# A change to a kernel

A Trainium2 kernel in raw Bass. Each change is traced through the code before it is run; then its result is given, and at the end why.

## The inputs

From the reference program:

~~~python
kernel_name = 'mk_dlrm_tower_d1_rec_r8_a4b44a'
~~~

The reference program's inputs, by name, type and shape:

~~~text
dense_ctx: float32 [512, 16]
ids: int32 [512, 32]
tbl_0: float32 [1000, 16]
tbl_1: float32 [12500, 16]
tbl_2: float32 [1250, 16]
tbl_3: float32 [12500, 16]
tbl_4: float32 [12500, 16]
tbl_5: float32 [1000, 16]
tbl_6: float32 [1250, 16]
tbl_7: float32 [1000, 16]
tbl_8: float32 [125000, 16]
tbl_9: float32 [125000, 16]
tbl_10: float32 [12500, 16]
tbl_11: float32 [12500, 16]
tbl_12: float32 [125000, 16]
tbl_13: float32 [1250, 16]
tbl_14: float32 [1250, 16]
tbl_15: float32 [12500, 16]
tbl_16: float32 [125000, 16]
tbl_17: float32 [1250, 16]
tbl_18: float32 [12500, 16]
tbl_19: float32 [12500, 16]
tbl_20: float32 [1250, 16]
tbl_21: float32 [1250, 16]
tbl_22: float32 [1000, 16]
tbl_23: float32 [1000, 16]
tbl_24: float32 [1250, 16]
tbl_25: float32 [12500, 16]
tbl_26: float32 [1000, 16]
tbl_27: float32 [1250, 16]
tbl_28: float32 [125000, 16]
tbl_29: float32 [1000, 16]
tbl_30: float32 [1000, 16]
tbl_31: float32 [12500, 16]
W_top1: float32 [272, 512]
b_top1: float32 [512]
W_top2: float32 [512, 256]
b_top2: float32 [256]
W_top3: float32 [256, 1]
L0_rec_W0: float32 [128, 1024]
L0_rec_b0: float32 [128]
L0_rec_W1: float32 [128, 2048]
L0_rec_b1: float32 [128]
L0_rec_W2: float32 [128, 2048]
L0_rec_b2: float32 [128]
~~~

## The kernel

This version passes the check below.

~~~python
from contextlib import ExitStack
import concourse.bass as bass
from concourse import mybir
F32 = mybir.dt.float32
F32R = mybir.dt.float32r
I32 = mybir.dt.int32
ALU = mybir.AluOpType
ACT = mybir.ActivationFunctionType
AX_X = mybir.AxisListType.X
P = 128
FIELDS = 32
EMB = 16
HALF = 64
COLS = 512
SAMPLES = COLS // EMB
QUARTER = P // FIELDS
LOOKUPS = SAMPLES // QUARTER
PAIR_TILES = FIELDS // 2 // QUARTER
REST = 3 * FIELDS
CROSS_TILES = FIELDS * HALF // P
UNIT = 2
UNITS = CROSS_TILES // UNIT
UNITS0 = PAIR_TILES // UNIT
SPLIT = {1: "pool", 3: "pool", 5: "dve", 6: "dve"}
SPLITS = len(SPLIT)
PLAINS = UNITS - SPLITS
PLAIN_RING = 4
SPLIT_RING = 4
LAG = 2
LOW_LAG = 1
XREP_PARTS = 4
ROT_DMAS = 2 * QUARTER + REST // FIELDS
TOP_DMAS = 7
CHUNK_SPLITS = 2 * SPLITS
CHUNK_PLAINS = 2 * PLAINS + UNITS0
assert 2 * CHUNK_SPLITS % SPLIT_RING == 0 and 2 * CHUNK_PLAINS % PLAIN_RING == 0
def fixed(c, value):
    return isinstance(c, int) and c == value
def cin_tower(nc, ids, offsets, table, w0a, w0b, w0_rest, w1, w2, biases, dense,
              top1, top1_bias, top2, top2_bias, top3, out):
    chunks = ids.shape[1] // LOOKUPS
    batch = chunks * SAMPLES
    hidden1 = top1.shape[1]
    hidden2 = top2.shape[2]
    tiles1 = hidden1 // P
    tiles2 = hidden2 // P
    assert chunks % 2 == 0 and chunks >= 6 and batch <= COLS
    assert tiles1 <= 4 and tiles2 <= 2
    x0_dram = nc.dram_tensor("x0_rows", (chunks, 2 * FIELDS, COLS), F32, kind="Internal").ap()
    with ExitStack() as ctx:
        def sb(name, shape, dt=F32):
            return ctx.enter_context(nc.sbuf_tensor(name, shape, dt))
        def bank(name):
            return ctx.enter_context(nc.psum_tensor(name, [P, COLS], F32))
        def sem(name):
            return ctx.enter_context(nc.semaphore(name))
        idx_local = sb("idx_local", [P, chunks * LOOKUPS], I32)
        idx_offset = sb("idx_offset", [P, LOOKUPS], I32)
        idx = sb("idx", [P, 2, LOOKUPS], I32)
        gathered = sb("gathered", [P, 2, LOOKUPS * EMB])
        rot = sb("rot", [P, PAIR_TILES + 2, COLS])
        xrep = sb("xrep", [P, 2, CROSS_TILES, COLS])
        z_plain = sb("z_plain", [P, PLAIN_RING, UNIT, COLS])
        z_whole = sb("z_whole", [P, SPLIT_RING, UNIT, COLS])
        z_high = sb("z_high", [P, SPLIT_RING, UNIT, COLS], F32R)
        z_low = sb("z_low", [P, SPLIT_RING, UNIT, COLS], F32R)
        rest_whole = sb("rest_whole", [REST, COLS])
        rest_parts = sb("rest_parts", [REST, COLS], F32R)
        kept01 = sb("kept01", [P, 2, COLS])
        kept2 = sb("kept2", [P, COLS])
        w0_sb = sb("w0_sb", [P, PAIR_TILES, P])
        w0b_sb = sb("w0b_sb", [P, PAIR_TILES, P])
        w_sb = [None, sb("w1_sb", [P, CROSS_TILES, P]), sb("w2_sb", [P, CROSS_TILES, P])]
        w_high = [None] + [sb(f"w{i}_high", [P, SPLITS, UNIT, P], F32R) for i in (1, 2)]
        w_low = [None] + [sb(f"w{i}_low", [P, SPLITS, UNIT, P], F32R) for i in (1, 2)]
        w_rest = sb("w_rest", [REST, P])
        w_rest_parts = sb("w_rest_parts", [REST, P], F32R)
        bias_sb = sb("bias_sb", [P, 3])
        sums01 = sb("sums01", [P, batch])
        sums2 = sb("sums2", [P, batch])
        top1_bias_sb = sb("top1_bias_sb", [P, tiles1])
        top2_bias_sb = sb("top2_bias_sb", [P, tiles2])
        top3_sb = sb("top3_sb", [P, tiles2])
        out_sb = sb("out_sb", [1, batch])
        spare = z_whole[:].rearrange("p r u n -> p (r u n)")
        top1_sb = spare[:, 0:2 * hidden1].rearrange("p (t n) -> p t n", t=2)
        top1d_sb = spare[0:EMB, 2 * hidden1:3 * hidden1]
        top2_sb = spare[:, 3 * hidden1:3 * hidden1 + tiles1 * hidden2].rearrange("p (t n) -> p t n", t=tiles1)
        dense_at = 3 * hidden1 + tiles1 * hidden2
        dense_sb = spare[0:EMB, dense_at:dense_at + batch]
        assert dense_at + batch <= SPLIT_RING * UNIT * COLS
        hid1 = z_plain[:].rearrange("p r u n -> p (r u) n")[:, 0:tiles1, 0:batch]
        hid2 = z_plain[:].rearrange("p r u n -> p (r u) n")[:, tiles1:tiles1 + tiles2, 0:batch]
        y = [bank("y0"), bank("y1"), bank("y2")]
        h = [bank("h0"), bank("h1")]
        mlp = [bank(f"mlp{i}") for i in range(3)] + [h[0]]
        ids_loaded = sem("ids_loaded")
        w0_loaded = sem("w0_loaded")
        w_loaded = [None, sem("w1_loaded"), sem("w2_loaded")]
        bias_loaded = sem("bias_loaded")
        top_loaded = sem("top_loaded")
        idx_ready = sem("idx_ready")
        pool_steps = sem("pool_steps")
        rows_gathered = [sem("rows_gathered_a"), sem("rows_gathered_b")]
        x0_stored = [sem("x0_stored_a"), sem("x0_stored_b")]
        rot_loaded = sem("rot_loaded")
        xrep_loaded = [[sem(f"xrep_loaded_{'ab'[u]}{q}") for q in range(XREP_PARTS)] for u in range(2)]
        w0_folded = sem("w0_folded")
        w_high_ready = sem("w_high_ready")
        w_low_ready = sem("w_low_ready")
        plain_made = sem("plain_made")
        plain_used = sem("plain_used")
        whole_made = sem("whole_made")
        high_made = sem("high_made")
        low_made = {"dve": sem("low_made_dve"), "pool": sem("low_made_pool")}
        split_used = sem("split_used")
        rest_made = sem("rest_made")
        rest_high = sem("rest_high")
        rest_low = sem("rest_low")
        rest_used = sem("rest_used")
        h_ready = [sem("h0_ready"), sem("h1_ready")]
        kept_ready = [sem("kept0_ready"), sem("kept1_ready"), sem("kept2_ready")]
        kept01_summed = sem("kept01_summed")
        kept2_summed = sem("kept2_summed")
        hid1_acc = sem("hid1_acc")
        hid1_ready = sem("hid1_ready")
        hid2_acc = sem("hid2_acc")
        hid2_ready = sem("hid2_ready")
        score_acc = sem("score_acc")
        score_ready = sem("score_ready")
        out_stored = sem("out_stored")
        def plain0(c, k):
            return k if fixed(c, 0) else UNITS0 + CHUNK_PLAINS * (c - 1) + PLAINS + k
        def plain_number(layer, c, k):
            before = sum(1 for j in range(k) if j not in SPLIT)
            if layer == 2:
                before += PLAINS + (0 if fixed(c, chunks - 1) else UNITS0)
            return UNITS0 + CHUNK_PLAINS * c + before
        def split_number(layer, c, k):
            before = sum(1 for j in range(k) if j in SPLIT) + (SPLITS if layer == 2 else 0)
            return CHUNK_SPLITS * c + before
        def low_number(layer, c, k):
            same = [j for j in SPLIT if SPLIT[j] == SPLIT[k]]
            return 2 * len(same) * c + (len(same) if layer == 2 else 0) + sum(1 for j in same if j < k)
        def plain_slot(layer, u, c, k):
            at = k if layer == 0 and fixed(c, 0) else (
                plain0(u, k) if layer == 0 and u else
                plain0(2, k) if layer == 0 else plain_number(layer, c if fixed(c, chunks - 1) else u, k))
            return at % PLAIN_RING
        def split_slot(layer, u, k):
            return split_number(layer, u, k) % SPLIT_RING
        def over_chunks(eng, pair):
            pair(0, 1, True, False)
            with eng.Fori(1, chunks // 2 - 1) as i:
                pair(2 * i, i + 1, False, False)
            pair(chunks - 2, chunks // 2, False, True)
        block = ctx.enter_context(nc.Block())
        @block.sync
        def _(sp):
            sp.dma_start(idx_local[:], ids).then_inc(ids_loaded, 16)
            sp.dma_start(idx_offset[:], offsets).then_inc(ids_loaded, 16)
            sp.dma_start(w0_sb[:], w0a).then_inc(w0_loaded, 16)
            sp.dma_start(w0b_sb[:], w0b).then_inc(w0_loaded, 16)
            for part in range(3):
                sp.dma_start(w_rest[FIELDS * part:FIELDS * (part + 1), :], w0_rest).then_inc(w0_loaded, 16)
            sp.dma_start(bias_sb[:], biases).then_inc(bias_loaded, 16)
            sp.dma_start(w_sb[1][:], w1).then_inc(w_loaded[1], 16)
            sp.dma_start(w_sb[2][:], w2).then_inc(w_loaded[2], 16)
            def store_x0(c, u, n):
                sp.wait_ge(rows_gathered[u], 16 * LOOKUPS * n)
                rows = x0_dram[c].rearrange("(two f) (s n) -> two (f s) n", two=2, s=QUARTER)
                for copy in range(2):
                    sp.dma_start(rows[copy], gathered[:, u, :]).then_inc(x0_stored[u], 16)
            def load_rot(c, u, n, start):
                sp.wait_ge(x0_stored[u], 32 * n)
                if not start:
                    sp.wait_ge(rest_made, c)
                for k in range(QUARTER):
                    rows = slice(FIELDS * k, FIELDS * (k + 1))
                    sp.dma_start(rot[rows, 0, :], x0_dram[c][0:FIELDS, :]).then_inc(rot_loaded, 16)
                    win = x0_dram[c][k:k + FIELDS, :]
                    src = bass.AP(tensor=win.tensor, offset=win.offset,
                                  ap=[[COLS, FIELDS], [QUARTER * COLS, PAIR_TILES], [1, COLS]])
                    sp.dma_start(rot[rows, 1:1 + PAIR_TILES, :], src).then_inc(rot_loaded, 16)
                    if k < REST // FIELDS:
                        sp.dma_start(rot[rows, 1 + PAIR_TILES, :],
                                     x0_dram[c][FIELDS // 2:FIELDS // 2 + FIELDS, :]).then_inc(rot_loaded, 16)
            def load_xrep(c, u, n, first):
                if not first:
                    sp.wait_ge(plain_made, plain_number(2, c - 2, UNITS))
                    sp.wait_ge(whole_made, split_number(2, c - 2, UNITS))
                per = CROSS_TILES // XREP_PARTS
                for q in range(XREP_PARTS):
                    for half in range(2):
                        win = x0_dram[c][2 * per * q + half:2 * per * q + half + 1, :]
                        src = bass.AP(tensor=win.tensor, offset=win.offset,
                                      ap=[[0, HALF], [2 * COLS, per], [1, COLS]])
                        sp.dma_start(xrep[HALF * half:HALF * (half + 1), u, per * q:per * (q + 1), :],
                                     src).then_inc(xrep_loaded[u][q], 16)
            def pair(c, n, first, last):
                for u in range(2):
                    store_x0(c + u, u, n)
                    load_rot(c + u, u, n, first and u == 0)
                    load_xrep(c + u, u, n, first)
            over_chunks(sp, pair)
            sp.dma_start(top1_bias_sb[:], top1_bias).then_inc(top_loaded, 16)
            sp.dma_start(top2_bias_sb[:], top2_bias).then_inc(top_loaded, 16)
            sp.dma_start(top3_sb[:], top3).then_inc(top_loaded, 16)
            for who, s in low_made.items():
                sp.wait_ge(s, 2 * sum(1 for e in SPLIT.values() if e == who) * chunks)
            sp.dma_start(dense_sb, dense).then_inc(top_loaded, 16)
            sp.dma_start(top1_sb, top1[0:2 * P, :].rearrange("(t p) n -> p t n", t=2)).then_inc(top_loaded, 16)
            sp.dma_start(top1d_sb, top1[2 * P:2 * P + EMB, :]).then_inc(top_loaded, 16)
            sp.dma_start(top2_sb, top2).then_inc(top_loaded, 16)
            sp.wait_ge(score_ready, 1)
            sp.dma_start(out, out_sb[:]).then_inc(out_stored, 16)
            sp.wait_ge(out_stored, 16)
        def make_low(eng, ns, who, layer, c, u, k):
            slot = split_slot(layer, u, k)
            eng.wait_ge(high_made, split_number(layer, c, k) + 1)
            ns.tensor_tensor(out=z_low[:, slot, :, :], in0=z_whole[:, slot, :, :],
                             in1=z_high[:, slot, :, :].bitcast(F32),
                             op=ALU.subtract).then_inc(low_made[who], 1)
        @block.gpsimd
        def _(pool):
            def begin_gathers(c, u, n):
                if not fixed(n, 0):
                    pool.wait_ge(x0_stored[u], 32 * n)
                    pool.sem_inc(pool_steps, 1)
                pool.wait_ge(ids_loaded, 32)
                nc.gpsimd.tensor_tensor(out=idx[:, u, :],
                                        in0=idx_local[:, bass.ds(c * LOOKUPS, LOOKUPS)],
                                        in1=idx_offset[:], op=ALU.add).then_inc(idx_ready, 1)
                pool.wait_ge(idx_ready, c + 1)
                pool.sem_inc(pool_steps, 1)
            def gather(u, q):
                nc.gpsimd.indirect_dma_start(
                    out=gathered[:, u, q * EMB:(q + 1) * EMB], out_offset=None, in_=table,
                    in_offset=bass.IndirectOffsetOnAxis(ap=idx[:, u, q:q + 1], axis=0),
                ).then_inc(rows_gathered[u], 16)
            def pair(c0, n, first, last):
                for u in range(2):
                    c = c0 + u
                    if not last:
                        begin_gathers(c + 2, u, n)
                    for layer in (1, 2):
                        for k in [k for k in sorted(SPLIT) if SPLIT[k] == "pool"]:
                            make_low(pool, nc.gpsimd, "pool", layer, c, u, k)
                        if layer == 1 and not last:
                            for q in range(LOOKUPS):
                                gather(u, q)
            for u in range(2):
                begin_gathers(u, u, 0)
                for q in range(LOOKUPS):
                    gather(u, q)
            over_chunks(pool, pair)
        @block.vector
        def _(dve):
            dve.wait_ge(w0_loaded, 16 * 5)
            for lo, hi in ((FIELDS, HALF), (HALF, P)):
                nc.vector.tensor_tensor(out=w0_sb[lo:hi, 0, :], in0=w0_sb[lo:hi, 0, :],
                                        in1=w0b_sb[lo:hi, 0, :], op=ALU.add).then_inc(w0_folded, 1)
            nc.vector.tensor_tensor(out=w0_sb[:, 1:PAIR_TILES, :], in0=w0_sb[:, 1:PAIR_TILES, :],
                                    in1=w0b_sb[:, 1:, :], op=ALU.add).then_inc(w0_folded, 1)
            dve.wait_ge(w_high_ready, 1)
            nc.vector.tensor_tensor(out=w_rest_parts[2 * FIELDS:REST, :], in0=w_rest[2 * FIELDS:REST, :],
                                    in1=w_rest_parts[2 * FIELDS:REST, :].bitcast(F32),
                                    op=ALU.subtract).then_inc(w_low_ready, 1)
            for layer in (1, 2):
                for j, k in enumerate(sorted(SPLIT)):
                    dve.wait_ge(w_high_ready, 1 + (layer - 1) * SPLITS + j + 1)
                    nc.vector.tensor_tensor(out=w_low[layer][:, j, :, :],
                                            in0=w_sb[layer][:, UNIT * k:UNIT * (k + 1), :],
                                            in1=w_high[layer][:, j, :, :].bitcast(F32),
                                            op=ALU.subtract).then_inc(w_low_ready, 1)
            def make_layer0(c, u):
                dve.wait_ge(rot_loaded, 16 * ROT_DMAS * (c + 1))
                for k in range(UNITS0):
                    if not fixed(c, 0):
                        dve.wait_ge(plain_used, plain0(c, k) - PLAIN_RING + 1)
                    nc.vector.tensor_tensor(
                        out=z_plain[:, plain_slot(0, u, c, k), :, :],
                        in0=rot[:, 1 + UNIT * k:1 + UNIT * (k + 1), :],
                        in1=rot[:, 0:1, :].to_broadcast([P, UNIT, COLS]),
                        op=ALU.mult).then_inc(plain_made, 1)
                if not fixed(c, 0):
                    dve.wait_ge(rest_low, c)
                nc.vector.tensor_tensor(out=rest_whole[:], in0=rot[0:REST, 1 + PAIR_TILES, :],
                                        in1=rot[0:REST, 0, :], op=ALU.mult).then_inc(rest_made, 1)
            def make_rest_low(c):
                dve.wait_ge(rest_high, c + 1)
                rows = slice(FIELDS, 2 * FIELDS)
                nc.vector.tensor_tensor(out=rest_parts[rows, :], in0=rest_whole[rows, :],
                                        in1=rest_parts[rows, :].bitcast(F32),
                                        op=ALU.subtract).then_inc(rest_low, 1)
            def make_unit(layer, c, u, k, start):
                if k in SPLIT:
                    number = split_number(layer, c, k)
                    out, made = z_whole[:, split_slot(layer, u, k), :, :], whole_made
                    if not (start and number < SPLIT_RING):
                        l2, c2, k2 = earlier_split(layer, c, k)
                        dve.wait_ge(low_made[SPLIT[k2]], low_number(l2, c2, k2) + 1)
                else:
                    number = plain_number(layer, c, k)
                    out, made = z_plain[:, plain_slot(layer, u, c, k), :, :], plain_made
                    if not (start and number < PLAIN_RING):
                        dve.wait_ge(plain_used, number - PLAIN_RING + 1)
                nc.vector.tensor_tensor(
                    out=out, in0=xrep[:, u, UNIT * k:UNIT * (k + 1), :],
                    in1=h[layer - 1][:].unsqueeze(1).to_broadcast([P, UNIT, COLS]),
                    op=ALU.mult).then_inc(made, 1)
            def earlier_split(layer, c, k):
                order = [(layer_, k_) for layer_ in (1, 2) for k_ in sorted(SPLIT)]
                at = order.index((layer, k)) - SPLIT_RING
                back = 0
                while at < 0:
                    at += len(order)
                    back += 1
                return order[at][0], c - back, order[at][1]
            def sum_kept(c, u):
                cols = bass.ds(c * SAMPLES, SAMPLES)
                dve.wait_ge(kept_ready[0], c + 1)
                dve.wait_ge(kept_ready[1], c + 1)
                nc.vector.tensor_reduce(out=sums01[:, cols],
                                        in_=kept01[:, u, :].rearrange("p (s e) -> p s e", e=EMB),
                                        axis=AX_X, op=ALU.add).then_inc(kept01_summed, 1)
                dve.wait_ge(kept_ready[2], c + 1)
                nc.vector.tensor_reduce(out=sums2[:, cols], in_=kept2[:].rearrange("p (s e) -> p s e", e=EMB),
                                        axis=AX_X, op=ALU.add).then_inc(kept2_summed, 1)
            def make_layer(layer, c, u, n, start):
                dve.wait_ge(h_ready[layer - 1], 2 * (c + 1))
                due = []
                for k in range(UNITS):
                    if layer == 1 and k % (UNITS // XREP_PARTS) == 0:
                        q = k // (UNITS // XREP_PARTS)
                        dve.wait_ge(xrep_loaded[u][q], 32 * n)
                    make_unit(layer, c, u, k, start)
                    for j in [j for j in due if k - j >= LAG or k == UNITS - 1]:
                        make_low(dve, nc.vector, "dve", layer, c, u, j)
                        due.remove(j)
                    if SPLIT.get(k) == "dve":
                        due.append(k)
                assert not due
            def pair(c0, n, first, last):
                for u in range(2):
                    c = c0 + u
                    start = first and u == 0
                    end = last and u == 1
                    make_layer(1, c, u, n, start)
                    if not end:
                        make_layer0(c + 1, 1 - u)
                    if not start:
                        sum_kept(c - 1, 1 - u)
                    if not end:
                        make_rest_low(c + 1)
                    make_layer(2, c, u, n, False)
            make_layer0(0, 0)
            make_rest_low(0)
            over_chunks(dve, pair)
            sum_kept(chunks - 1, 1)
            dve.wait_ge(score_acc, 1)
            nc.vector.tensor_copy(out_sb[:], y[2][0:1, 0:batch]).then_inc(score_ready, 1)
        @block.tensor
        def _(pe):
            def layer0(c, u):
                if not fixed(c, 0):
                    pe.wait_ge(h_ready[0], 2 * c)
                    pe.wait_ge(kept_ready[0], c)
                for k in range(UNITS0):
                    pe.wait_ge(plain_made, plain0(c, k) + 1)
                    for t in range(UNIT):
                        last = nc.tensor.matmul(y[0][:], w0_sb[:, UNIT * k + t, :],
                                                z_plain[:, plain_slot(0, u, c, k), t, :],
                                                start=k + t == 0, stop=False)
                    last.then_inc(plain_used, 1)
                pe.wait_ge(rest_low, c + 1)
                nc.tensor.matmul(y[0][:], w_rest_parts[:], rest_parts[:],
                                 start=False, stop=True).then_inc(rest_used, 1)
            def low_product(layer, c, u, k):
                pe.wait_ge(low_made[SPLIT[k]], low_number(layer, c, k) + 1)
                slot = split_slot(layer, u, k)
                for t in range(UNIT):
                    last = nc.tensor.matmul(y[layer][:], w_high[layer][:, sorted(SPLIT).index(k), t, :],
                                            z_low[:, slot, t, :], start=False, stop=False)
                last.then_inc(split_used, 1)
            def cross(layer, c, u, start):
                if not start:
                    if layer == 1:
                        pe.wait_ge(h_ready[1], 2 * c)
                    pe.wait_ge(kept_ready[layer], c)
                due = []
                for k in range(UNITS):
                    if k in SPLIT:
                        pe.wait_ge(high_made, split_number(layer, c, k) + 1)
                        slot = split_slot(layer, u, k)
                        j = sorted(SPLIT).index(k)
                        for t in range(UNIT):
                            nc.tensor.matmul(y[layer][:], w_high[layer][:, j, t, :], z_high[:, slot, t, :],
                                             start=False, stop=False)
                            nc.tensor.matmul(y[layer][:], w_low[layer][:, j, t, :], z_high[:, slot, t, :],
                                             start=False, stop=False)
                    else:
                        pe.wait_ge(plain_made, plain_number(layer, c, k) + 1)
                        if k == UNITS - 1:
                            for j in due:
                                low_product(layer, c, u, j)
                            due = []
                        for t in range(UNIT):
                            last = nc.tensor.matmul(y[layer][:], w_sb[layer][:, UNIT * k + t, :],
                                                    z_plain[:, plain_slot(layer, u, c, k), t, :],
                                                    start=k + t == 0, stop=k == UNITS - 1 and t == UNIT - 1)
                        last.then_inc(plain_used, 1)
                    for j in [j for j in due if k - j >= LOW_LAG]:
                        low_product(layer, c, u, j)
                        due.remove(j)
                    if k in SPLIT:
                        due.append(k)
            def pair(c0, n, first, last):
                for u in range(2):
                    c = c0 + u
                    start = first and u == 0
                    cross(1, c, u, start)
                    if not (last and u == 1):
                        layer0(c + 1, 1 - u)
                    cross(2, c, u, start)
            pe.wait_ge(w0_folded, 3)
            pe.wait_ge(w_low_ready, 1)
            layer0(0, 0)
            pe.wait_ge(w_low_ready, 1 + 2 * SPLITS)
            over_chunks(pe, pair)
            pe.wait_ge(top_loaded, 16 * TOP_DMAS)
            pe.wait_ge(kept01_summed, chunks)
            pe.wait_ge(kept2_summed, chunks)
            for t in range(tiles1):
                cols = slice(P * t, P * (t + 1))
                nc.tensor.matmul(mlp[t][:, 0:batch], top1d_sb[:, cols], dense_sb, start=True, stop=False)
                nc.tensor.matmul(mlp[t][:, 0:batch], top1_sb[:, 0, cols], sums01[:], start=False, stop=False)
                nc.tensor.matmul(mlp[t][:, 0:batch], top1_sb[:, 1, cols], sums2[:],
                                 start=False, stop=True).then_inc(hid1_acc, 1)
            for t in range(tiles2):
                for k in range(tiles1):
                    pe.wait_ge(hid1_ready, k + 1)
                    last = nc.tensor.matmul(y[t][:, 0:batch], top2_sb[:, k, P * t:P * (t + 1)], hid1[:, k, :],
                                            start=k == 0, stop=k == tiles1 - 1)
                last.then_inc(hid2_acc, 1)
            for k in range(tiles2):
                pe.wait_ge(hid2_ready, k + 1)
                last = nc.tensor.matmul(y[2][0:1, 0:batch], top3_sb[:, k:k + 1], hid2[:, k, :],
                                        start=k == 0, stop=k == tiles2 - 1)
            last.then_inc(score_acc, 1)
        @block.scalar
        def _(act):
            def relu(dst, src, bias):
                return nc.scalar.activation(dst, src, ACT.Relu, bias=bias)
            def round_high(dst, src):
                return nc.scalar.activation(dst, src, ACT.Copy)
            def make_high(layer, c, u, k, start):
                act.wait_ge(whole_made, split_number(layer, c, k) + 1)
                if not (start and split_number(layer, c, k) < SPLIT_RING):
                    act.wait_ge(split_used, split_number(layer, c, k) - SPLIT_RING + 1)
                slot = split_slot(layer, u, k)
                round_high(z_high[:, slot, :, :], z_whole[:, slot, :, :]).then_inc(high_made, 1)
            def make_rest_high(c):
                act.wait_ge(rest_made, c + 1)
                if not fixed(c, 0):
                    act.wait_ge(rest_used, c)
                round_high(rest_parts[:], rest_whole[:]).then_inc(rest_high, 1)
            def evacuate(layer, c, u):
                if layer == 0:
                    act.wait_ge(rest_used, c + 1)
                else:
                    act.wait_ge(plain_used, plain_number(1, c, UNITS))
                up = slice(HALF, P)
                bias = bias_sb[up, layer:layer + 1]
                relu(h[layer][up, :], y[layer][up, :], bias).then_inc(h_ready[layer], 1)
                relu(h[layer][0:HALF, :], y[layer][up, :], bias).then_inc(h_ready[layer], 1)
                if layer == 0 and not (fixed(c, 0) or fixed(c, 1)):
                    act.wait_ge(kept01_summed, c - 1)
                relu(kept01[HALF * layer:HALF * (layer + 1), u, :], y[layer][0:HALF, :],
                     bias_sb[0:HALF, layer:layer + 1]).then_inc(kept_ready[layer], 1)
            def evacuate2(c):
                act.wait_ge(plain_used, plain_number(2, c, UNITS))
                if not fixed(c, 0):
                    act.wait_ge(kept2_summed, c)
                relu(kept2[:], y[2][:], bias_sb[:, 2:3]).then_inc(kept_ready[2], 1)
            def pair(c0, n, first, last):
                for u in range(2):
                    c = c0 + u
                    start = first and u == 0
                    end = last and u == 1
                    for j, k in enumerate(sorted(SPLIT)):
                        make_high(1, c, u, k, start)
                        if j == 1 and not start:
                            evacuate2(c - 1)
                    if not end:
                        make_rest_high(c + 1)
                    evacuate(1, c, u)
                    for j, k in enumerate(sorted(SPLIT)):
                        make_high(2, c, u, k, False)
                        if j == 1 and not end:
                            evacuate(0, c + 1, 1 - u)
            act.wait_ge(w0_loaded, 16 * 5)
            round_high(w_rest_parts[:], w_rest[:]).then_inc(w_high_ready, 1)
            for layer in (1, 2):
                act.wait_ge(w_loaded[layer], 16)
                for j, k in enumerate(sorted(SPLIT)):
                    round_high(w_high[layer][:, j, :, :],
                               w_sb[layer][:, UNIT * k:UNIT * (k + 1), :]).then_inc(w_high_ready, 1)
            act.wait_ge(bias_loaded, 16)
            make_rest_high(0)
            evacuate(0, 0, 0)
            over_chunks(act, pair)
            evacuate2(chunks - 1)
            act.wait_ge(top_loaded, 16 * TOP_DMAS)
            for t in range(tiles1):
                act.wait_ge(hid1_acc, t + 1)
                relu(hid1[:, t, :], mlp[t][:, 0:batch], top1_bias_sb[:, t:t + 1]).then_inc(hid1_ready, 1)
            for t in range(tiles2):
                act.wait_ge(hid2_acc, t + 1)
                relu(hid2[:, t, :], y[t][:, 0:batch], top2_bias_sb[:, t:t + 1]).then_inc(hid2_ready, 1)
_INS = ["ids", "offsets", "table", "w0a", "w0b", "w0_rest", "w1", "w2", "biases", "dense",
        "top1", "top1_bias", "top2", "top2_bias", "top3"]
def _laid_out(inputs):
    import numpy as np
    f = {k: np.asarray(v) for k, v in inputs.items()}
    a = {}
    tables = [f[f"tbl_{i}"] for i in range(FIELDS)]
    starts = np.cumsum([0] + [t.shape[0] for t in tables[:-1]])
    batch = f["ids"].shape[0]
    chunks = batch // SAMPLES
    a["ids"] = f["ids"].T.reshape(FIELDS, chunks, QUARTER, LOOKUPS).transpose(0, 2, 1, 3).reshape(P, -1)
    a["offsets"] = np.repeat(starts.astype(np.int32), QUARTER * LOOKUPS).reshape(P, LOOKUPS)
    a["table"] = np.concatenate(tables, axis=0)
    w0 = f["L0_rec_W0"].reshape(P, FIELDS, FIELDS)
    d, g = np.meshgrid(np.arange(FIELDS // 2), np.arange(FIELDS), indexing="ij")
    for name, rows, cols in (("w0a", g, (g + d) % FIELDS), ("w0b", (g + d) % FIELDS, g)):
        a[name] = w0[:, rows, cols].reshape(P, PAIR_TILES, P).transpose(2, 1, 0)
    g = np.arange(FIELDS)
    a["w0_rest"] = w0[:, g, (g + FIELDS // 2) % FIELDS].T
    for i in (1, 2):
        w = f[f"L0_rec_W{i}"].reshape(P, CROSS_TILES, P)
        a[f"w{i}"] = w.transpose(2, 1, 0)
    a["biases"] = np.stack([f[f"L0_rec_b{i}"] for i in range(3)], axis=1)
    a["dense"] = f["dense_ctx"].T
    a["top1"] = f["W_top1"]
    a["top1_bias"] = f["b_top1"].reshape(-1, P).T
    a["top2"] = f["W_top2"].reshape(-1, P, f["W_top2"].shape[1]).transpose(1, 0, 2)
    a["top2_bias"] = f["b_top2"].reshape(-1, P).T
    a["top3"] = f["W_top3"].reshape(-1, P).T
    return {k: np.ascontiguousarray(v) for k, v in a.items()}
def kernel(**inputs):
    import numpy as np
    import concourse.bacc as bacc
    from concourse.bass_utils import run_bass_kernel_spmd
    laid = _laid_out(inputs)
    batch = np.asarray(inputs["ids"]).shape[0]
    nc = bacc.Bacc("TRN2", target_bir_lowering=False, num_devices=1)
    args = [nc.dram_tensor(name, laid[name].shape, mybir.dt.from_np(laid[name].dtype),
                           kind="ExternalInput").ap() for name in _INS]
    out = nc.dram_tensor("score", (1, batch), F32, kind="ExternalOutput").ap()
    cin_tower(nc, *args, out)
    r = run_bass_kernel_spmd(nc, [{name: laid[name] for name in _INS}], core_ids=[0])
    return r.results[0]["score"].reshape(batch, 1)
~~~

## The check

Each version is built for the chip and then run in the instruction-level simulator with its race detector on. The run must end, and the outputs must be finite and agree with the reference within bounds. A version can fail by a data race, a semaphore race, a deadlock, NaN or inf, wrong values, a read of memory that it has not written, or a refusal by the build. The simulator fills memory that was never written with NaN and refuses most reads of bytes that still belong to an earlier tile.

## Change 1, to the kernel above

~~~diff
--- before.py
+++ after.py
@@ -16,12 +16,13 @@
 QUARTER = P // FIELDS
 LOOKUPS = SAMPLES // QUARTER
 PAIR_TILES = FIELDS // 2 // QUARTER
+ROWS = FIELDS + FIELDS // 2
 REST = 3 * FIELDS
 CROSS_TILES = FIELDS * HALF // P
 UNIT = 2
 UNITS = CROSS_TILES // UNIT
 UNITS0 = PAIR_TILES // UNIT
-SPLIT = {1: "pool", 3: "pool", 5: "dve", 6: "dve"}
+SPLIT = {1: "pool", 2: "dve", 3: "pool", 5: "pool", 6: "dve"}
 SPLITS = len(SPLIT)
 PLAINS = UNITS - SPLITS
 PLAIN_RING = 4
@@ -29,16 +30,16 @@
 LAG = 2
 LOW_LAG = 1
 XREP_PARTS = 4
-ROT_DMAS = 2 * QUARTER + REST // FIELDS
+ROT_DMAS = 3
 TOP_DMAS = 7
 CHUNK_SPLITS = 2 * SPLITS
 CHUNK_PLAINS = 2 * PLAINS + UNITS0
 assert 2 * CHUNK_SPLITS % SPLIT_RING == 0 and 2 * CHUNK_PLAINS % PLAIN_RING == 0
 def fixed(c, value):
     return isinstance(c, int) and c == value
-def cin_tower(nc, ids, offsets, table, w0a, w0b, w0_rest, w1, w2, biases, dense,
+def cin_tower(nc, ids, table, w0a, w0b, w0_rest, w1, w2, biases, dense,
               top1, top1_bias, top2, top2_bias, top3, out):
-    chunks = ids.shape[1] // LOOKUPS
+    chunks = ids.shape[1] // LOOKUPS - 1
     batch = chunks * SAMPLES
     hidden1 = top1.shape[1]
     hidden2 = top2.shape[2]
@@ -46,7 +47,7 @@
     tiles2 = hidden2 // P
     assert chunks % 2 == 0 and chunks >= 6 and batch <= COLS
     assert tiles1 <= 4 and tiles2 <= 2
-    x0_dram = nc.dram_tensor("x0_rows", (chunks, 2 * FIELDS, COLS), F32, kind="Internal").ap()
+    x0_dram = nc.dram_tensor("x0_rows", (chunks, ROWS, COLS), F32, kind="Internal").ap()
     with ExitStack() as ctx:
         def sb(name, shape, dt=F32):
             return ctx.enter_context(nc.sbuf_tensor(name, shape, dt))
@@ -54,17 +55,18 @@
             return ctx.enter_context(nc.psum_tensor(name, [P, COLS], F32))
         def sem(name):
             return ctx.enter_context(nc.semaphore(name))
-        idx_local = sb("idx_local", [P, chunks * LOOKUPS], I32)
-        idx_offset = sb("idx_offset", [P, LOOKUPS], I32)
+        idx_local = sb("idx_local", [P, (chunks + 1) * LOOKUPS], I32)
+        idx_offset = idx_local[:, chunks * LOOKUPS:(chunks + 1) * LOOKUPS]
         idx = sb("idx", [P, 2, LOOKUPS], I32)
         gathered = sb("gathered", [P, 2, LOOKUPS * EMB])
-        rot = sb("rot", [P, PAIR_TILES + 2, COLS])
+        rot = sb("rot", [P, PAIR_TILES + 1, COLS])
+        rest_rot = sb("rest_rot", [FIELDS, 2, COLS])
         xrep = sb("xrep", [P, 2, CROSS_TILES, COLS])
         z_plain = sb("z_plain", [P, PLAIN_RING, UNIT, COLS])
         z_whole = sb("z_whole", [P, SPLIT_RING, UNIT, COLS])
         z_high = sb("z_high", [P, SPLIT_RING, UNIT, COLS], F32R)
         z_low = sb("z_low", [P, SPLIT_RING, UNIT, COLS], F32R)
-        rest_whole = sb("rest_whole", [REST, COLS])
+        rest_whole = sb("rest_whole", [FIELDS, COLS])
         rest_parts = sb("rest_parts", [REST, COLS], F32R)
         kept01 = sb("kept01", [P, 2, COLS])
         kept2 = sb("kept2", [P, COLS])
@@ -158,7 +160,6 @@
         @block.sync
         def _(sp):
             sp.dma_start(idx_local[:], ids).then_inc(ids_loaded, 16)
-            sp.dma_start(idx_offset[:], offsets).then_inc(ids_loaded, 16)
             sp.dma_start(w0_sb[:], w0a).then_inc(w0_loaded, 16)
             sp.dma_start(w0b_sb[:], w0b).then_inc(w0_loaded, 16)
             for part in range(3):
@@ -168,23 +169,21 @@
             sp.dma_start(w_sb[2][:], w2).then_inc(w_loaded[2], 16)
             def store_x0(c, u, n):
                 sp.wait_ge(rows_gathered[u], 16 * LOOKUPS * n)
-                rows = x0_dram[c].rearrange("(two f) (s n) -> two (f s) n", two=2, s=QUARTER)
-                for copy in range(2):
-                    sp.dma_start(rows[copy], gathered[:, u, :]).then_inc(x0_stored[u], 16)
+                rows = x0_dram[c].rearrange("f (s n) -> (f s) n", s=QUARTER)
+                sp.dma_start(rows[0:P, :], gathered[:, u, :]).then_inc(x0_stored[u], 16)
+                sp.dma_start(rows[P:ROWS * QUARTER, :], gathered[0:P // 2, u, :]).then_inc(x0_stored[u], 16)
             def load_rot(c, u, n, start):
                 sp.wait_ge(x0_stored[u], 32 * n)
                 if not start:
                     sp.wait_ge(rest_made, c)
-                for k in range(QUARTER):
-                    rows = slice(FIELDS * k, FIELDS * (k + 1))
-                    sp.dma_start(rot[rows, 0, :], x0_dram[c][0:FIELDS, :]).then_inc(rot_loaded, 16)
-                    win = x0_dram[c][k:k + FIELDS, :]
-                    src = bass.AP(tensor=win.tensor, offset=win.offset,
-                                  ap=[[COLS, FIELDS], [QUARTER * COLS, PAIR_TILES], [1, COLS]])
-                    sp.dma_start(rot[rows, 1:1 + PAIR_TILES, :], src).then_inc(rot_loaded, 16)
-                    if k < REST // FIELDS:
-                        sp.dma_start(rot[rows, 1 + PAIR_TILES, :],
-                                     x0_dram[c][FIELDS // 2:FIELDS // 2 + FIELDS, :]).then_inc(rot_loaded, 16)
+                at = x0_dram[c]
+                def window(first_row, *dims):
+                    return bass.AP(tensor=at.tensor, offset=at[first_row:first_row + 1, :].offset,
+                                   ap=[[COLS * step, count] for step, count in dims] + [[1, COLS]])
+                sp.dma_start(rot[:, 0, :], window(0, (1, FIELDS), (0, QUARTER))).then_inc(rot_loaded, 16)
+                sp.dma_start(rot[:, 1:1 + PAIR_TILES, :],
+                             window(0, (1, FIELDS), (1, QUARTER * PAIR_TILES))).then_inc(rot_loaded, 16)
+                sp.dma_start(rest_rot[:], window(0, (1, FIELDS), (FIELDS // 2, 2))).then_inc(rot_loaded, 16)
             def load_xrep(c, u, n, first):
                 if not first:
                     sp.wait_ge(plain_made, plain_number(2, c - 2, UNITS))
@@ -215,6 +214,11 @@
             sp.wait_ge(score_ready, 1)
             sp.dma_start(out, out_sb[:]).then_inc(out_stored, 16)
             sp.wait_ge(out_stored, 16)
+        def make_rest_low(eng, ns, c):
+            eng.wait_ge(rest_high, 2 * (c + 1))
+            ns.tensor_tensor(out=rest_parts[FIELDS:2 * FIELDS, :], in0=rest_whole[:],
+                             in1=rest_parts[0:FIELDS, :].bitcast(F32),
+                             op=ALU.subtract).then_inc(rest_low, 1)
         def make_low(eng, ns, who, layer, c, u, k):
             slot = split_slot(layer, u, k)
             eng.wait_ge(high_made, split_number(layer, c, k) + 1)
@@ -227,10 +231,10 @@
                 if not fixed(n, 0):
                     pool.wait_ge(x0_stored[u], 32 * n)
                     pool.sem_inc(pool_steps, 1)
-                pool.wait_ge(ids_loaded, 32)
+                pool.wait_ge(ids_loaded, 16)
                 nc.gpsimd.tensor_tensor(out=idx[:, u, :],
                                         in0=idx_local[:, bass.ds(c * LOOKUPS, LOOKUPS)],
-                                        in1=idx_offset[:], op=ALU.add).then_inc(idx_ready, 1)
+                                        in1=idx_offset, op=ALU.add).then_inc(idx_ready, 1)
                 pool.wait_ge(idx_ready, c + 1)
                 pool.sem_inc(pool_steps, 1)
             def gather(u, q):
@@ -249,19 +253,18 @@
                         if layer == 1 and not last:
                             for q in range(LOOKUPS):
                                 gather(u, q)
+                        if layer == 1 and not (last and u == 1):
+                            make_rest_low(pool, nc.gpsimd, c + 1)
             for u in range(2):
                 begin_gathers(u, u, 0)
                 for q in range(LOOKUPS):
                     gather(u, q)
+            make_rest_low(pool, nc.gpsimd, 0)
             over_chunks(pool, pair)
         @block.vector
         def _(dve):
             dve.wait_ge(w0_loaded, 16 * 5)
-            for lo, hi in ((FIELDS, HALF), (HALF, P)):
-                nc.vector.tensor_tensor(out=w0_sb[lo:hi, 0, :], in0=w0_sb[lo:hi, 0, :],
-                                        in1=w0b_sb[lo:hi, 0, :], op=ALU.add).then_inc(w0_folded, 1)
-            nc.vector.tensor_tensor(out=w0_sb[:, 1:PAIR_TILES, :], in0=w0_sb[:, 1:PAIR_TILES, :],
-                                    in1=w0b_sb[:, 1:, :], op=ALU.add).then_inc(w0_folded, 1)
+            nc.vector.tensor_tensor(out=w0_sb[:], in0=w0_sb[:], in1=w0b_sb[:], op=ALU.add).then_inc(w0_folded, 1)
             dve.wait_ge(w_high_ready, 1)
             nc.vector.tensor_tensor(out=w_rest_parts[2 * FIELDS:REST, :], in0=w_rest[2 * FIELDS:REST, :],
                                     in1=w_rest_parts[2 * FIELDS:REST, :].bitcast(F32),
@@ -285,14 +288,8 @@
                         op=ALU.mult).then_inc(plain_made, 1)
                 if not fixed(c, 0):
                     dve.wait_ge(rest_low, c)
-                nc.vector.tensor_tensor(out=rest_whole[:], in0=rot[0:REST, 1 + PAIR_TILES, :],
-                                        in1=rot[0:REST, 0, :], op=ALU.mult).then_inc(rest_made, 1)
-            def make_rest_low(c):
-                dve.wait_ge(rest_high, c + 1)
-                rows = slice(FIELDS, 2 * FIELDS)
-                nc.vector.tensor_tensor(out=rest_parts[rows, :], in0=rest_whole[rows, :],
-                                        in1=rest_parts[rows, :].bitcast(F32),
-                                        op=ALU.subtract).then_inc(rest_low, 1)
+                nc.vector.tensor_tensor(out=rest_whole[:], in0=rest_rot[:, 1, :],
+                                        in1=rest_rot[:, 0, :], op=ALU.mult).then_inc(rest_made, 1)
             def make_unit(layer, c, u, k, start):
                 if k in SPLIT:
                     number = split_number(layer, c, k)
@@ -351,11 +348,8 @@
                         make_layer0(c + 1, 1 - u)
                     if not start:
                         sum_kept(c - 1, 1 - u)
-                    if not end:
-                        make_rest_low(c + 1)
                     make_layer(2, c, u, n, False)
             make_layer0(0, 0)
-            make_rest_low(0)
             over_chunks(dve, pair)
             sum_kept(chunks - 1, 1)
             dve.wait_ge(score_acc, 1)
@@ -423,7 +417,7 @@
                     if not (last and u == 1):
                         layer0(c + 1, 1 - u)
                     cross(2, c, u, start)
-            pe.wait_ge(w0_folded, 3)
+            pe.wait_ge(w0_folded, 1)
             pe.wait_ge(w_low_ready, 1)
             layer0(0, 0)
             pe.wait_ge(w_low_ready, 1 + 2 * SPLITS)
@@ -464,7 +458,9 @@
                 act.wait_ge(rest_made, c + 1)
                 if not fixed(c, 0):
                     act.wait_ge(rest_used, c)
-                round_high(rest_parts[:], rest_whole[:]).then_inc(rest_high, 1)
+                for part in (0, 2):
+                    round_high(rest_parts[FIELDS * part:FIELDS * (part + 1), :],
+                               rest_whole[:]).then_inc(rest_high, 1)
             def evacuate(layer, c, u):
                 if layer == 0:
                     act.wait_ge(rest_used, c + 1)
@@ -518,7 +514,7 @@
             for t in range(tiles2):
                 act.wait_ge(hid2_acc, t + 1)
                 relu(hid2[:, t, :], y[t][:, 0:batch], top2_bias_sb[:, t:t + 1]).then_inc(hid2_ready, 1)
-_INS = ["ids", "offsets", "table", "w0a", "w0b", "w0_rest", "w1", "w2", "biases", "dense",
+_INS = ["ids", "table", "w0a", "w0b", "w0_rest", "w1", "w2", "biases", "dense",
         "top1", "top1_bias", "top2", "top2_bias", "top3"]
 def _laid_out(inputs):
     import numpy as np
@@ -528,13 +524,17 @@
     starts = np.cumsum([0] + [t.shape[0] for t in tables[:-1]])
     batch = f["ids"].shape[0]
     chunks = batch // SAMPLES
-    a["ids"] = f["ids"].T.reshape(FIELDS, chunks, QUARTER, LOOKUPS).transpose(0, 2, 1, 3).reshape(P, -1)
-    a["offsets"] = np.repeat(starts.astype(np.int32), QUARTER * LOOKUPS).reshape(P, LOOKUPS)
+    rows = f["ids"].T.reshape(FIELDS, chunks, QUARTER, LOOKUPS).transpose(0, 2, 1, 3).reshape(P, -1)
+    offsets = np.repeat(starts.astype(rows.dtype), QUARTER * LOOKUPS).reshape(P, LOOKUPS)
+    a["ids"] = np.concatenate([rows, offsets], axis=1)
     a["table"] = np.concatenate(tables, axis=0)
     w0 = f["L0_rec_W0"].reshape(P, FIELDS, FIELDS)
-    d, g = np.meshgrid(np.arange(FIELDS // 2), np.arange(FIELDS), indexing="ij")
-    for name, rows, cols in (("w0a", g, (g + d) % FIELDS), ("w0b", (g + d) % FIELDS, g)):
-        a[name] = w0[:, rows, cols].reshape(P, PAIR_TILES, P).transpose(2, 1, 0)
+    g, k, t = np.meshgrid(np.arange(FIELDS), np.arange(QUARTER), np.arange(PAIR_TILES), indexing="ij")
+    other = (g + PAIR_TILES * k + t) % FIELDS
+    a["w0a"] = w0[:, g, other].reshape(P, P, PAIR_TILES).transpose(1, 2, 0)
+    w0b = w0[:, other, g]
+    w0b[:, :, 0, 0] = 0
+    a["w0b"] = w0b.reshape(P, P, PAIR_TILES).transpose(1, 2, 0)
     g = np.arange(FIELDS)
     a["w0_rest"] = w0[:, g, (g + FIELDS // 2) % FIELDS].T
     for i in (1, 2):
~~~

### Trace

1. Hunks in order.
- Constants: `ROWS` = 48; `SPLIT` has five entries, so `SPLITS` = 5, `PLAINS` = 3, `CHUNK_SPLITS` = 10, `CHUNK_PLAINS` = 8; `ROT_DMAS` = 3.
- Signature: `offsets` is dropped, `chunks` loses one block, `x0_dram` has 48 rows.
- SBUF: `idx_offset` is a view of `idx_local`; `rot` has 5 tiles; `rest_rot` is new; `rest_whole` has 32 partitions; `w_high` and `w_low` grow.
- Sync: one `ids_loaded` DMA; new second store; three `rot_loaded` DMAs.
- `make_rest_low` is shared, waits `rest_high >= 2*(c+1)`, runs on GpSimd.
- Vector: one fold, `w0_folded` = 1; rest product from `rest_rot`.
- Scalar: two `round_high` copies per chunk.
- Host: `ids` concatenated, `w0a` and `w0b` relaid.

2. Asserts: 20 % 4 = 0 and 16 % 4 = 0. Units 0, 4, 7 stay plain, so `start=True` (k=0) and `stop` (k=7) remain on plain matmuls.

3. Does SBUF still fit? Bytes per partition, passing version: xrep 65536, four z buffers 65536, rot 12288, rest_whole and rest_parts 4096, kept 6144, w0 pair 4096, w_sb 16384, w_high and w_low 4 x 4096 = 16384, w_rest pair 1024, gathered 1024, sums and out_sb at batch 512 at most 6144, indices and biases about 650. Total about 199300. The change: rot -2048, rest_rot +4096, four split weights +1024 each = +4096, net +6144, about 205450. The Trainium skill, "SBUF — State Buffer", gives about 208 KiB (212992) usable. The margin exceeds 7 KiB.

4. Indices. `ids` has (chunks+1)*8 columns; the last 8 are the offsets, read by `idx_offset`. One DMA gives `ids_loaded` = 16, which is the value awaited. Closed.

5. `store_x0`. `rows` is [192, 128]; rows 0..127 take fields 0..31, rows 128..191 take partitions 0..63, fields 0..15, as x0 rows 32..47. Two DMAs keep `x0_stored[u]` at 32 per use. `load_xrep` reads rows up to 2*4*3+1+2*3 = 31, inside.

6. `load_rot` windows. First: [[512,32],[0,4],[1,512]] into `rot[:, 0, :]`; partition 4g+k gets row g. Second: [[512,32],[512,16],[1,512]] into [128,4,512]; flat block 16g+j lands at partition 4g + j//4, tile j%4, row g+j = g+4k+t, largest 31+15 = 46. Third: rows g and g+16, largest 47. All are written rows. Element counts match: 128 x 512, 512 x 512, 64 x 512. The dimension shapes of the first two differ between the sides ([32,4] against 128; [32,16] against [128,4]); how the builder matches them is not printed, so nothing is concluded from it.

7. Weights. `w0[:, g, other]` is [out, g, k, t], reshaped to partition 4g+k, tile t, with `other` = g+4k+t mod 32, as in step 6. Distance 0 is k=0, t=0, where `w0b[:, :, 0, 0] = 0` prevents double counting. The single fold is right and PE waits `w0_folded >= 1`.

8. Overwrite of `rot` and `rest_rot`: `sp.wait_ge(rest_made, c)` follows the last Vector read of chunk c-1. `rot_loaded >= 48*(c+1)` counts three DMAs, and the next three are held by that same wait.

9. Rest parts. Scalar writes partitions 0..31 and 64..95 with the high part after `rest_made >= c+1` and `rest_used >= c`. GpSimd writes partitions 32..63 with whole minus high after `rest_high >= 2(c+1)`; both inputs start at partition 0, all in SBUF. Weights are high, high, low over the three blocks, so the sum is wh*zh + wh*zl + wl*zh. The write to 32..63 follows PE's read through `rest_used`, then `rest_high`. `dve.wait_ge(rest_low, c)` guards `rest_whole`. No race is left here.

10. Can the new GpSimd waits deadlock? The indentation puts the call inside the layer loop, after the gathers. GpSimd: gathers 0, 1, `make_rest_low(0)`; this needs `rest_made` 1 from `make_layer0(0, 0)`, which needs only chunk 0's rot. Then `begin_gathers(2, 0, 1)` waits `x0_stored[0] >= 32`, already met. `make_rest_low(c+1)` needs `make_layer0(c+1)`, needing rot of c+1, gathered a chunk earlier. Sync: `load_xrep(c)` waits layer 2 of c-2, before `store_x0(c+1)`; Vector needs rot(c+1) only after layer 1 of c, which needs xrep(c) anyway.

11. Split ring, order k = 1, 2, 3, 5, 6, numbers 0..4 in layer 1 and 5..9 in layer 2, ring 4. Vector, layer 1, chunk 0: k0, k1, k2, k3, k4, low(2) at k=4 (`LAG` 2), k5, k6 (number 4, slot 0, waits the low of (1,0,1), `low_made["pool"] >= 1`), k7, low(6). Scalar's high number 4 waits `split_used >= 1`, raised by PE's `low_product(1)` after k=2's high matmuls. PE then does k3 highs, `low_product(2)`, which needs Vector past k4. k4 waits `plain_used` of the plain four back: plain number 3 at chunk 0 is skipped under `start`. Progress holds.

12. Middle trips: Scalar places `evacuate2(c-1)` after j=1 (k=2), needing `plain_used >= plain_number(2, c-1, 8)` = 2+8(c-1)+3+2+3 = 8c+2, met when cross 2 of c-1 ends. PE's `cross(1, c)` waits `kept_ready[1] >= c` only. In layer 2, Scalar runs highs k1, k2, then `evacuate(0, c+1)` needing `rest_used >= c+2`, from `layer0(c+1)`, which precedes `cross(2)` on PE and needs `rest_low`, which GpSimd makes before its layer-2 lows. Does Scalar's high 5 block? It waits `split_used >= 2`, from cross 1, done. `evacuate(0, c+1)` overwrites `h[0]` after Vector's layer 1 reads, via `rest_made`.

13. Plain ring: Vector k4 of layer 2 is number 8c+8 and waits `plain_used >= 8c+5`, the end of cross 1; k7 waits 8c+6, layer 0's first unit. Layer-0 units 8c+5, 8c+6 wait 8c+2, 8c+3. None depend on later Vector work. Slots: `plain0(2,k)` = 13+k and `plain0(1,k)` = 5+k agree mod 4 with every chunk after chunk 0, since 8 % 4 = 0; split slots use 10u mod 4, matching the parity of c. Last chunk drops `UNITS0` consistently.

14. `split_used` order: low products run k = 1, 2, 3, 5, 6, the number order. `z_low` slot reuse follows `high_made`, which follows `split_used`. `z_whole` reuse waits the low four back; for number 5, (1,c,2) is a Vector low, `low_number`+1 = 4c+1, issued earlier. Final counts: pool 6*chunks, dve 4*chunks, matching the sync wait.

15. Gathers against stores: gathers for c+2 follow `x0_stored[u] >= 32n`, unchanged. GpSimd's third low (k=5) before the gathers needs high number 3, independent of them.

16. Weighing. No race, deadlock or wrong value was found. The riskiest new access is GpSimd's write of `rest_parts[32:64]`, closed by `eng.wait_ge(rest_high, 2 * (c + 1))`. The open risk is a build refusal of the windows of step 6. The forecast is a pass.

Verdict before the run: it passes the check (chance of passing: 66 in 100).

### Result

The version failed with a data race.

~~~text
RaceCondition: Serialization hazard (Pool instruction with Q7 core 0 writing SBUF partitions 32-47 then Pool instruction with Q7 core 2 writing SBUF partitions 32-47): the earlier instruction is Pool instruction #24 and engine Pool is only synchronized with Pool instructions through #15 when the current instruction issues; two Q7 cores both reading, or both writing, the same 16 SBUF partitions at the same time can corrupt data and hang the Pool engine (seen on trn2 hardware). Make the Pool engine wait for the earlier instruction's completion before it issues the current one.
Earlier instruction:
I-344 :  PL TensorTensor wait:S[rest_high]>=2 out=[dt.float32r@rest_parts_set+16384:[[512, 32], [1, 512]]] in=[dt.float32@rest_whole_set:[[512, 32], [1, 512]], dt.float32@rest_parts_set:[[512, 32], [1, 512]]] op=AluOpType.subtract  update:S[rest_low]++1
Current instruction:
I-348 :  PL TensorTensor wait:S[ids_loaded]>=16 out=[dt.int32@idx_set:[[16, 128], [1, 8]]] in=[dt.int32@idx_local_set+16:[[136, 128], [1, 8]], dt.int32@idx_local_set+128:[[136, 128], [1, 8]]] op=AluOpType.add  update:S[idx_ready]++1
~~~

## Trying a fix

Instruction #24, I-344, is `make_rest_low(pool, nc.gpsimd, 0)`. Its output `rest_parts[FIELDS:2 * FIELDS, :]` starts at partition 32, and cores are counted from the operand's start, so core 0 writes 32-47. I-348, the next `begin_gathers` add, spans 128 partitions, so core 2 writes 32-47. The Pool engine is synchronized only through #15; its waits on `x0_stored` and `ids_loaded` do not cover `rest_low`. The moved call set this off. In the pair loop the same clash also stands ahead of the call, after `make_low`, and behind it, before the next `make_low`. A repair must align the cores or wait on both sides. Starting every operand at partition 0 mends all places: the low part moves to block 0, computed in place, with high copies in blocks 1 and 2.

~~~diff
--- before.py
+++ after.py
@@ -216,6 +216,6 @@
             sp.wait_ge(out_stored, 16)
         def make_rest_low(eng, ns, c):
-            eng.wait_ge(rest_high, 2 * (c + 1))
-            ns.tensor_tensor(out=rest_parts[FIELDS:2 * FIELDS, :], in0=rest_whole[:],
+            eng.wait_ge(rest_high, 3 * (c + 1))
+            ns.tensor_tensor(out=rest_parts[0:FIELDS, :], in0=rest_whole[:],
                              in1=rest_parts[0:FIELDS, :].bitcast(F32),
                              op=ALU.subtract).then_inc(rest_low, 1)
@@ -459,5 +459,5 @@
                 if not fixed(c, 0):
                     act.wait_ge(rest_used, c)
-                for part in (0, 2):
+                for part in range(3):
                     round_high(rest_parts[FIELDS * part:FIELDS * (part + 1), :],
                                rest_whole[:]).then_inc(rest_high, 1)
~~~

All Pool compute operands now start at partition 0, so each core keeps its own 16 partitions. Three Scalar copies raise `rest_high` to 3(c+1), the value awaited. Blocks 0 and 1 both meet high weights and block 2 low weights, so exchanging low and high keeps the sum. PE's `rest_low` wait and Scalar's `rest_used` wait still order the reuse. The new risks are the in-place subtract on GpSimd and a fault hidden by this early stop; both look small. Chance of passing: 87 in 100.

The patched version passed the check.

The run confirms that the patch cures the fault under the check; it was not run on a chip. It adds no wait and keeps the subtract on GpSimd, at the price of a third Scalar copy per chunk. The two hunks were tested only together. The cause's "must align the cores or wait on both sides" is too narrow: the subtract could also have gone back to the Vector engine. The code shows no other place to mend.

## Why change 1 failed

Two Q7 cores must not both write, or both read, the same 16 partitions at once, even in different tensors; the rule comes from the message. The Trainium skill, "GPSIMD Engine Reference", states that consecutive Pool instructions do not order the cores. Before the change, every Pool `tensor_tensor` had its operands start at partition 0, so no core met another's partitions. On trn2 such meetings have been seen to corrupt data and hang the engine; whether they happen depends on timing.

The trace in hindsight. Step 9 recorded the deciding fact, "GpSimd writes partitions 32..63", and then closed falsely with "No race is left here." It checked only other engines' accesses to the same bytes, and did not ask which Q7 core writes an output that starts at partition 32.

Step 10 listed the very pair, `make_rest_low(0)` and then `begin_gathers(2, 0, 1)`, but tested it only for deadlock. The skill's warning that Pool instructions are no barrier between cores pointed at this neighbour.

Step 16 is false where it calls the write "closed by `eng.wait_ge(rest_high, 2 * (c + 1))`". That wait orders it after Scalar, not against the next Pool instruction. The risk it named, the windows of step 6, was no fault: they built, and the patched version keeps them. The counts of steps 3 and 11-14 hold on recount.

Step 12 is also false where it says that `cross(1, c)` waits "`kept_ready[1] >= c` only": the code has `pe.wait_ge(h_ready[1], 2 * c)` before it. This does no harm, since Scalar's `evacuate` raises `h_ready[1]` before `kept_ready[1]`.

To carry over. When a compute instruction moves to GpSimd, count the Q7 cores from the start partition of each of its operands. This matters also where all its operands start at the same partition, if that is not where the neighbours' operands start. Where another Pool instruction writes the same 16 partitions through a different core, or reads what this one reads through a different core, in any tensor, the later of the two must be issued after a wait or an explicit drain that covers the earlier one's completion; a wait that implies it through other engines also serves. Where the same core serves those partitions in both, this clash does not arise.
